# A change to a kernel

A Trainium2 kernel in raw Bass for eight cores. Each change is traced through the code before it is run; then its result is given, and at the end why.

## The inputs

From the reference program:

~~~python
kernel_name = 'mk_seq_postln_d1_jaxref_1024_dd55cb'
def setup_inputs(seed: int = 0):
    np.random.seed(seed)
    _w = jnp.asarray
    def _L0_attn_setup():
        import jax, jax.numpy as jnp
        import numpy as np
        B, S, HID = (2, 2048, 1024)
        NH, NKV, D = (16, 4, 64)
        SCALE = 1.0 / np.sqrt(D).astype(np.float32)
        SOFTCAP = 30.0
        WINDOW = 1024
        NEG = -1e+30
        key = jax.random.key(seed)
        kx, kq, kk, kv, ko = jax.random.split(key, 5)
        std = 0.02
        return {'x': jax.random.normal(kx, (B, S, HID), jnp.float32), 'Wq': jax.random.normal(kq, (NH * D, HID), jnp.float32) * std, 'Wk': jax.random.normal(kk, (NKV * D, HID), jnp.float32) * std, 'Wv': jax.random.normal(kv, (NKV * D, HID), jnp.float32) * std, 'Wo': jax.random.normal(ko, (HID, NH * D), jnp.float32) * std}
    _L0_attn_in = _L0_attn_setup()
    def _L0_ffn_setup():
        import jax, jax.numpy as jnp
        import numpy as np
        EPS = 1e-05
        def _quantize(W):
            gamma = jnp.mean(jnp.abs(W))
            return jnp.clip(jnp.round(W / (gamma + EPS)), -1.0, 1.0)
        key = jax.random.key(seed)
        k_x, k_w1, k_b1, k_w2, k_b2 = jax.random.split(key, 5)
        n_embd = 1024
        d_ff = 4 * n_embd
        B, S = (4, 4096)
        bound1 = 1.0 / np.sqrt(n_embd)
        bound2 = 1.0 / np.sqrt(d_ff)
        x = jax.random.normal(k_x, (B, S, n_embd), dtype=jnp.float32)
        W1 = jax.random.uniform(k_w1, (d_ff, n_embd), jnp.float32, -bound1, bound1)
        b1 = jax.random.uniform(k_b1, (d_ff,), jnp.float32, -bound1, bound1)
        W2 = jax.random.uniform(k_w2, (n_embd, d_ff), jnp.float32, -bound2, bound2)
        b2 = jax.random.uniform(k_b2, (n_embd,), jnp.float32, -bound2, bound2)
        return {'x': x, 'W1': W1, 'b1': b1, 'W2': W2, 'b2': b2}
    _L0_ffn_in = _L0_ffn_setup()
    _d = {
        "L0_attn_x": _L0_attn_in["x"],
        "L0_attn_Wq": _L0_attn_in["Wq"],
        "L0_attn_Wk": _L0_attn_in["Wk"],
        "L0_attn_Wv": _L0_attn_in["Wv"],
        "L0_attn_Wo": _L0_attn_in["Wo"],
        "L0_ffn_W1": _L0_ffn_in["W1"],
        "L0_ffn_b1": _L0_ffn_in["b1"],
        "L0_ffn_W2": _L0_ffn_in["W2"],
        "L0_ffn_b2": _L0_ffn_in["b2"],
    }
    _x0 = _d["L0_attn_x"]
    _d["L0_attn_x"] = jax.random.normal(jax.random.fold_in(jax.random.key(seed), 1), (4, 4096, 1024), dtype=_x0.dtype)
    del _x0
    return _d
~~~

## The kernel

This version passes the check below. Parts that the changes do not touch are left out, as marked.

~~~python
import numpy as np
import ml_dtypes
from contextlib import ExitStack
import concourse.bass as bass
import concourse.mybir as mybir
from concourse.bass_utils import run_bass_kernel_spmd
F32 = mybir.dt.float32
BF16 = mybir.dt.bfloat16
FP8 = mybir.dt.float8e4
I16 = mybir.dt.int16
AF = mybir.ActivationFunctionType
ALU = mybir.AluOpType
AX = mybir.AxisListType
NEG = -1.0e30
ROUND = 12582912.0
B, S, DM = 4, 4096, 1024
NH, NKV, HD = 16, 4, 64
WINDOW = 1024
QTOK = 2048
CTX = 3072
DCH = DM // 128
NCB = CTX // 512
NBLK = QTOK // 512
NREL = 9
CTXCH = CTX // 128
DFF = 4096
NFC = DFF // 128
EPS = 1e-5
QCNT = float(DM * DFF)
NUNIT = 32
NTILE = NUNIT * NREL
NCHUNK = NTILE // 3
NSLOT = 129
NRING = 6
NPASS = 64
def spread(slots, first, per, items):
    for n, item in enumerate(items):
        slots[first + int(n / per)].append(item)
def f1_items(k):
    return [("f1", k, fc) for fc in range(NFC)]
def f2_items(k, lo, hi):
    return [("f2", k, dc * 4 + q) for dc in range(lo, hi) for q in range(4)]
def wo_items(k):
    return [("wo", k, hc) for hc in range(DCH)]
def k_item(cb, p):
    return ("k", cb, p)
def v_items(cb):
    return [("v", cb, 0), ("v", cb, 1)]
def q_items(cb, half):
    return [("q", cb, half * 4 + j) for j in range(4)]
# ... lines 51 to 54 left out
PROLOGUE = (q_items(2, 0) + [("k", 0, 0), ("s", 0, 0), ("s", 1, 0)] + v_items(0)
            + [("s", 2, 0), ("s", 3, 0), ("k", 1, 0), ("s", 4, 0)])
SQRT_OF = {("st1", 0): 0, ("st1", 1): 1, ("st2", 0): 2, ("st1", 2): 3, ("st2", 1): 4,
           ("st1", 3): 5, ("st2", 2): 6, ("st2", 3): 7}
def plan():
    fill = [[] for _ in range(NSLOT)]
    spread(fill, 0, 2, [k_item(2, 0)] + v_items(1) + v_items(2))
    spread(fill, 3, 1.67,
           [k_item(0, 1), k_item(1, 1), k_item(2, 1)] + q_items(2, 1)
           + [k_item(3, 0)] + v_items(3) + q_items(3, 0) + [k_item(3, 1)] + q_items(3, 1)
           + [k_item(4, 0)] + v_items(4) + q_items(4, 0) + [k_item(4, 1)]
           + [k_item(5, 0)] + v_items(5) + q_items(5, 0) + [k_item(5, 1)])
    fill[15].append(("gam", 0, 0))
    spread(fill, 24, 2,
           q_items(4, 1)[:2] + wo_items(0) + q_items(4, 1)[2:]
           + [("st1", 0, 0), ("st1", 0, 1)] + q_items(5, 1))
    spread(fill, 34, 2, f1_items(0))
    fill[46].append(("gam", 1, 0))
    first = f2_items(0, 0, 1)
    for dc in range(1, 4):
        first += wo_items(1)[3 * dc - 3:3 * dc] + f2_items(0, dc, dc + 1)
    first += f2_items(0, 4, 5) + [("st1", 1, 0), ("st1", 1, 1)] + f2_items(0, 5, 8)
    spread(fill, 50, 2.2, first)
    spread(fill, 69, 3.3,
           f1_items(1)[:6] + [("st2", 0, 0), ("st2", 0, 1)] + f1_items(1)[6:]
           + f2_items(1, 0, 1) + wo_items(2) + f2_items(1, 1, 4)
           + [("st1", 2, 0), ("st1", 2, 1)] + f2_items(1, 4, 8))
    late = (f1_items(2)[:6] + [("st2", 1, 0), ("st2", 1, 1)] + f1_items(2)[6:]
            + f2_items(2, 0, 1) + wo_items(3) + f2_items(2, 1, 4)
            + [("st1", 3, 0), ("st1", 3, 1)] + f2_items(2, 4, 8)
            + f1_items(3)[:6] + [("st2", 2, 0), ("st2", 2, 1)] + f1_items(3)[6:]
            + f2_items(3, 0, 8) + [("st2", 3, 0), ("st2", 3, 1)])
    spread(fill, 92, 4, late)
    where = {item: c for c in range(NSLOT) for item in fill[c]}
    aux = [[] for _ in range(NSLOT)]
    spread(aux, 2, 2.5, [("gamma", i, 0) for i in range(32)])
    aux[15].append(("thr", 0, 0))
    spread(aux, 16, 2.2, [("quant", i, 0) for i in range(26)])
    spread(aux, 33, 2, [("quant", i, 0) for i in range(26, 32)])
    spread(aux, 19, 1.5, [("gamma", i, 0) for i in range(32, 41)])
    spread(aux, 34, 2, [("gamma", i, 0) for i in range(41, NPASS)])
    aux[46].append(("thr", 1, 0))
    spread(aux, 46, 2.3, [("quant", i, 0) for i in range(32, NPASS)])
    sqrt_at = {}
    for k in range(NBLK):
        spread(aux, where[("wo", k, DCH - 1)], 4, [("cast1", k, dc) for dc in range(DCH)])
        c = where[("st1", k, 1)] + (1 if k < 3 else 0)
        sqrt_at[c] = SQRT_OF[("st1", k)]
        spread(aux, c + 1, 4, [("norm1", k, dc) for dc in range(DCH)])
        c = where[("st2", k, 1)] + (1 if k < 3 else 0)
        sqrt_at[c] = SQRT_OF[("st2", k)]
        aux[c + (1 if k < 3 else 0)].append(("rstd2", k, 0))
    return fill, aux, sqrt_at
FILL, AUX, SQRT_AT = plan()
WHERE = {item: c for c in range(NSLOT) for item in FILL[c]}
AUX_AT = {task: c for c in range(NSLOT) for task in AUX[c]}
def group_table():
    groups, scalar_n, vector_n = {}, 0, 0
    order = [(item, "v") for item in PROLOGUE if item[0] != "s"]
    for c in range(NSLOT):
        for pos, item in enumerate(FILL[c]):
            order.append((item, "s" if item[0] == "f1" and pos in (0, 2) else "v"))
    n = 0
    for item, who in order:
        if item[0] == "f2" and item[2] % 4:
# ... lines 120 to 129 left out
GROUP = group_table()
BY_INDEX = {v[0]: v for v in GROUP.values()}
# ... lines 132 to 134 left out
        for kind, k, j in FILL[c]:
# ... lines 136 to 146 left out
            last[tiles[key]] = GROUP[(kind, k, j)][0]
    return tiles, last
TILES, TILE_LAST = tile_table()
def sync_order():
    at = {GROUP[item][0]: c for item, c in WHERE.items()}
    free = max(WHERE[("k", 5, 1)], WHERE[("q", 5, 3)]) + 1
    loads = []
    for i in range(NPASS):
        loads.append((AUX_AT[("gamma", i - 4, 0)] if i >= 4 else -1, "gamma", i, 0))
    for (kind, k, t), m in TILES.items():
        key = at[TILE_LAST[m - NRING]] if m >= NRING else free
        if k == 0 and kind != "wo":
            key = max(key, AUX_AT[("quant", (0 if kind == "f1" else 32) + 2 * t + 1, 0)])
        loads.append((key, kind, k, t))
    loads.append((8, "x", 0, 0))
    loads.append((AUX_AT[("gamma", NPASS - 1, 0)] + 1, "x", 1, 0))
    loads.append((WHERE[("wo", 2, 0)] - 2, "x", 2, 0))
    loads.append((WHERE[("wo", 3, 0)] - 2, "x", 3, 0))
    return sorted(loads, key=lambda load: load[0])
SEMS = ("consts", "lds", "vrl", "bl", "gwk", "gwv", "gwq0", "gwq1", "xb0", "xb1", "xb2", "xb3", "wos",
        "qin0", "qin1", "qin2", "qin3", "q1red", "gpart", "thr", "vch",
        "qld0", "qld1", "qld2", "qm", "q2cmp", "qout0", "qout1",
        "score", "tanh", "expd", "pv", "normd", "g", "ga", "gd",
        "w0", "w1", "w2", "w3", "w4", "w5", "xl0", "xl1",
        "cast1", "cast2", "var", "sqd", "rs1", "rs2", "x2b", "gch", "ln2o", "ln2v", "ost0", "ost1", "ost3")
def build_nc():
    nc = bass.Bass("TRN2", target_bir_lowering=False)
    xP = nc.dram_tensor("xP", [NCB, 128, DCH * 512], F32, kind="ExternalInput").ap()
    wqP = nc.dram_tensor("wqP", [2, 128, DCH * 512], F32, kind="ExternalInput").ap()
    wkP = nc.dram_tensor("wkP", [128, DCH * 256], F32, kind="ExternalInput").ap()
    wvP = nc.dram_tensor("wvP", [128, DCH * 256], F32, kind="ExternalInput").ap()
    woP = nc.dram_tensor("woP", [DCH, 128, DCH * 128], F32, kind="ExternalInput").ap()
    w1P = nc.dram_tensor("w1P", [32, 128, 1024], F32, kind="ExternalInput").ap()
    w2P = nc.dram_tensor("w2P", [32, 128, 1024], F32, kind="ExternalInput").ap()
    b1c = nc.dram_tensor("b1c", [128, NFC], F32, kind="ExternalInput").ap()
    b2c = nc.dram_tensor("b2c", [128, DCH], F32, kind="ExternalInput").ap()
    trimask = nc.dram_tensor("trimask", [128, 1024], BF16, kind="ExternalInput").ap()
    identin = nc.dram_tensor("identin", [128, 128], BF16, kind="ExternalInput").ap()
    validrep = nc.dram_tensor("validrep", [128, CTXCH * 64], BF16, kind="ExternalInput").ap()
    outP = nc.dram_tensor("outP", [NBLK, 128, DCH * 512], F32, kind="ExternalOutput").ap()
    wob = nc.dram_tensor("wob", [DCH, 128, DCH * 128], BF16).ap()
    w1q = nc.dram_tensor("w1q", [16, 128, 2048], FP8).ap()
    w2q = nc.dram_tensor("w2q", [16, 128, 2048], FP8).ap()
    es = ExitStack()
    with es:
        sem = {name: es.enter_context(nc.semaphore(name)) for name in SEMS}
        sb = lambda name, shape, dt: es.enter_context(nc.sbuf_tensor(name, shape, dt))
        ps = lambda name, shape: es.enter_context(nc.psum_tensor(name, shape, F32))
        tri_sb = sb("tri_sb", [128, 1024], BF16)
        id_sb = sb("id_sb", [128, 128], BF16)
        b1_sb = sb("b1_sb", [128, NFC], F32)
        b2_sb = sb("b2_sb", [128, DCH], F32)
# ... lines 199 to 201 left out
        gpart = sb("gpart", [128, 32], F32)
        gsum = sb("gsum", [128, 2], F32)
        inv = sb("inv", [128, 2], F32)
        cm30 = sb("cm30", [128, 1], F32)
        KT = sb("KT", [128, 2 * CTX], BF16)
        Vv = sb("Vv", [128, CTXCH * 256], BF16)
        vrep = sb("vrep", [128, CTXCH * 64], BF16)
        QT = sb("QT", [128, NBLK * DCH * 512], BF16)
# ... lines 210 to 214 left out
        mean1 = sb("mean1", [128, 512], F32)
        rstd1 = sb("rstd1", [128, 512], F32)
        mean2 = sb("mean2", [128, 512], F32)
        rstd2 = sb("rstd2", [128, 512], F32)
        var_sb = sb("var_sb", [128, 512], F32)
        sig_sb = sb("sig_sb", [128, 512], F32)
        qld = [sb(f"qld{i}", [128, 1024], F32) for i in range(3)]
        qint = [q[:].bitcast(I16).rearrange("p (n two) -> p n two", two=2)[:, :, 0] for q in qld]
        qout = [sb(f"qout{i}", [128, 1024], FP8) for i in range(2)]
        with ExitStack() as early:
            sbe = lambda name, shape, dt: early.enter_context(nc.sbuf_tensor(name, shape, dt))
            qin = [sbe(f"qin{i}", [128, 1024], F32) for i in range(4)]
# ... lines 227 to 241 left out
        x2 = [x2a, x2b_t]
# ... lines 243 to 248 left out
        def g_done(item):
            return GROUP[item][0] + 1
        def weight(tile, fc_or_dc):
            return ring8[TILES[tile] % NRING][:, fc_or_dc * 128:(fc_or_dc + 1) * 128]
        def p_sync(sync):
            def load_tile(kind, k, t):
# ... lines 255 to 263 left out
                else:
                    item = t if kind == "f1" else 16 + t
                    if k == 0:
                        sync.wait_ge(sem["qout0"], 16 * (item + 1))
                        sync.wait_ge(sem["qout1"], 16 * (item + 1))
                    dst, src = ring8[m % NRING][:, :], (w1q if kind == "f1" else w2q)[t]
                sync.dma_start(dst, src).then_inc(sem[f"w{m % NRING}"], 16)
            def x_load(k):
                if k >= 2:
                    sync.wait_ge(sem[f"ost{k % 2}"], 16 * (k // 2))
                if k == 1:
                    sync.wait_ge(sem["q1red"], NPASS)
                sync.dma_start(x2[k % 2][:, :], xP[k + 2]).then_inc(sem[f"xl{k % 2}"], 16)
            def gamma_load(i):
                if i >= 4:
                    sync.wait_ge(sem["q1red"], i - 3)
                src = w1P[i] if i < 32 else w2P[i - 32]
                sync.dma_start(qin[i % 4][:, :], src).then_inc(sem[f"qin{i % 4}"], 16)
            sync.dma_start(id_sb[:, :], identin).then_inc(sem["lds"], 16)
            sync.dma_start(tri_sb[:, :], trimask).then_inc(sem["lds"], 16)
            sync.wait_ge(sem["gwk"], 16)
            sync.dma_start(vrep[:, :], validrep).then_inc(sem["vrl"], 16)
            sync.wait_ge(sem["gwv"], 16)
            sync.dma_start(b1_sb[:, :], b1c).then_inc(sem["bl"], 16)
            sync.dma_start(b2_sb[:, :], b2c).then_inc(sem["bl"], 16)
            sync.wait_ge(sem["xb2"], 16)
            for _, kind, a, b in sync_order():
                if kind == "gamma":
                    gamma_load(a)
                elif kind == "x":
                    x_load(a)
                else:
                    load_tile(kind, a, b)
# ... lines 297 to 303 left out
        def p_gpsimd(gpsimd):
            ch = [0]
            def chain(ins):
                ins.then_inc(sem["gch"], 1)
                ch[0] += 1
                gpsimd.wait_ge(sem["gch"], ch[0])
            def xb_load(cb):
                buf, count = xbuf_of[cb]
                if cb == 4:
                    gpsimd.wait_ge(sem["g"], g_done(("k", 0, 1)))
                elif cb == 5:
                    gpsimd.wait_ge(sem["g"], g_done(("k", 1, 1)))
                gpsimd.dma_start(xb[buf][:, :], xP[cb]).then_inc(sem[f"xb{buf}"], 16)
            gpsimd.dma_start(wq_h[0][:, :], wqP[0]).then_inc(sem["gwq0"], 16)
            xb_load(2)
            gpsimd.dma_start(wk_bf[:, :], wkP).then_inc(sem["gwk"], 16)
            xb_load(0)
            gpsimd.dma_start(wv_bf[:, :], wvP).then_inc(sem["gwv"], 16)
            xb_load(1)
            gpsimd.dma_start(wq_h[1][:, :], wqP[1]).then_inc(sem["gwq1"], 16)
            for cb in (3, 4, 5):
                xb_load(cb)
            for hc in range(DCH):
                gpsimd.dma_start(wob[hc], woP[hc]).then_inc(sem["wos"], 16)
            def quant_load(i):
                src = w1P[i] if i < 32 else w2P[i - 32]
                gpsimd.dma_start(qld[i % 3][:, :], src).then_inc(sem[f"qld{i % 3}"], 16)
            def quant_store(i):
                dst = (w1q if i < 32 else w2q)[(i % 32) // 2][:, (i % 2) * 1024:(i % 2 + 1) * 1024]
                gpsimd.dma_start(dst, qout[i % 2][:, :]).then_inc(sem[f"qout{i % 2}"], 16)
            gpsimd.wait_ge(sem["q1red"], 24)
            for i in range(3):
                quant_load(i)
            for i in range(NPASS):
                w = i // 32
                if i % 32 == 0:
                    gpsimd.wait_ge(sem["thr"], w + 1)
                gpsimd.wait_ge(sem[f"qld{i % 3}"], 16 * (i // 3 + 1))
                gpsimd.tensor_scalar(qld[i % 3][:, :], qld[i % 3][:, :], inv[:, w:w + 1], ROUND,
                                     ALU.mult, ALU.add).then_inc(sem["qm"], 1)
                if i >= 1:
                    gpsimd.wait_ge(sem["q2cmp"], i)
                    quant_store(i - 1)
                    if i + 2 < NPASS:
                        quant_load(i + 2)
            gpsimd.wait_ge(sem["q2cmp"], NPASS)
            quant_store(NPASS - 1)
            def ln2_out(k):
                gpsimd.wait_ge(sem["rs2"], k + 1)
                xk = x2[k % 2]
                for dc in range(DCH if k < 3 else 4):
                    c = slice(dc * 512, (dc + 1) * 512)
                    chain(gpsimd.tensor_tensor(xk[:, c], xk[:, c], mean2[:, :], ALU.subtract))
                    gpsimd.tensor_tensor(xk[:, c], xk[:, c], rstd2[:, :], ALU.mult
                                         ).then_inc(sem["ln2o"], 1)
                    if k == 3:
                        gpsimd.wait_ge(sem["ln2o"], k * DCH + dc + 1)
                        gpsimd.dma_start(outP[k][:, c], xk[:, c]).then_inc(sem["ost1"], 16)
                if k < 3:
                    gpsimd.wait_ge(sem["ln2o"], (k + 1) * DCH)
                    gpsimd.dma_start(outP[k], xk[:, :]).then_inc(sem[f"ost{k % 2}"], 16)
            for k in range(NBLK):
                ln2_out(k)
        def p_tensor(tensor):
            def bank(item):
                n = GROUP[item][0]
                if n >= 2:
                    _, who, count = BY_INDEX[n - 2]
                    tensor.wait_ge(sem["ga" if who == "s" else "gd"], count)
                return gps[n % 2]
            def evacuated(item):
                _, who, count = GROUP[item]
                tensor.wait_ge(sem["ga" if who == "s" else "gd"], count)
# ... lines 377 to 380 left out
            def tile_in(tile):
                m = TILES[tile]
                tensor.wait_ge(sem[f"w{m % NRING}"], 16 * (m // NRING + 1))
# ... lines 384 to 394 left out
                tensor.wait_ge(sem["gwv"], 16)
# ... lines 396 to 415 left out
                tile_in(("wo", k, hc))
# ... lines 417 to 430 left out
                s = sem["cast1" if kind == "st1" else "cast2"]
# ... lines 432 to 439 left out
            def ffn1(k, fc):
                tile = ("f1", k, fc // 2)
                tile_in(tile)
                if fc == 0:
                    tensor.wait_ge(sem["x2b"], DCH * (k + 1))
                out = bank(("f1", k, fc))
                for dc in range(DCH):
                    mm = tensor.matmul(out[:, :], weight(tile, (fc % 2) * 8 + dc), QT_r[:, k, dc, :],
                                       start=(dc == 0), stop=(dc == DCH - 1))
                mm.then_inc(sem["g"], 1)
            def ffn2(k, j):
# ... lines 451 to 508 left out
            def pv(c):
# ... lines 510 to 514 left out
                P = Pst[c % 2]
# ... lines 516 to 557 left out
        def p_scalar(scalar):
            def relu(it):
                _, k, fc = it
                n = GROUP[it][0]
                scalar.wait_ge(sem["g"], n + 1)
                scalar.activation(hT[:, fc * 512:(fc + 1) * 512], gps[n % 2][:, :], AF.Relu,
                                  bias=b1_sb[:, fc:fc + 1], scale=1.0).then_inc(sem["ga"], 1)
            def sigma(n):
                scalar.wait_ge(sem["var"], n + 1)
                if n >= 1:
                    scalar.wait_ge(sem["rs1"], sum(1 for key, m in SQRT_OF.items() if m < n and key[0] == "st1"))
                    scalar.wait_ge(sem["rs2"], sum(1 for key, m in SQRT_OF.items() if m < n and key[0] == "st2"))
                scalar.activation(sig_sb[:, :], var_sb[:, :], AF.Sqrt).then_inc(sem["sqd"], 1)
            def tanh(T):
                scalar.wait_ge(sem["score"], T + 1)
                if T % 3 == 0 and T >= 3:
                    scalar.wait_ge(sem["expd"], T // 3)
                scalar.activation(Tst[:, (T % 3) * 1024:(T % 3 + 1) * 1024], spsP[T % 2][:, :],
                                  AF.Tanh, scale=1.0 / 240.0).then_inc(sem["tanh"], 1)
            scalar.wait_ge(sem["consts"], 1)
            scalar.wait_ge(sem["bl"], 16 * 2)
            for c in range(NSLOT):
                if c < NCHUNK:
                    for T in range(3 * c, 3 * c + 3):
                        tanh(T)
                if c >= 1 and len(FILL[c - 1]) > 2 and FILL[c - 1][2][0] == "f1":
                    relu(FILL[c - 1][2])
                if c < NCHUNK:
                    scalar.wait_ge(sem["tanh"], 3 * c + 3)
                    if c >= 2:
                        scalar.wait_ge(sem["pv"], c - 1)
                    scalar.activation(Pst[c % 2][:, :], Tst[:, :], AF.Exp, bias=cm30[:, :],
                                      scale=30.0).then_inc(sem["expd"], 1)
                if FILL[c] and FILL[c][0][0] == "f1":
                    relu(FILL[c][0])
                if c in SQRT_AT:
                    sigma(SQRT_AT[c])
        def p_vector(vector):
            ch = [0]
            def chain(ins):
                ins.then_inc(sem["vch"], 1)
                ch[0] += 1
                vector.wait_ge(sem["vch"], ch[0])
# ... lines 601 to 612 left out
            def gamma_reduce(i):
                vector.wait_ge(sem[f"qin{i % 4}"], 16 * (i // 4 + 1))
                vector.tensor_reduce(
                    qred[:, (i % 32) * 8:(i % 32) * 8 + 8], qin[i % 4][:].rearrange("p (a x) -> p a x", a=8),
                    AX.X, ALU.add, apply_absolute_value=True).then_inc(sem["q1red"], 1)
            def gamma_parts(w):
                vector.wait_ge(sem["q1red"], 32 * (w + 1))
                vector.tensor_reduce(
                    gpart[:, w * 16:(w + 1) * 16],
                    qred[:, :].rearrange("p (a x) -> p a x", a=16),
                    AX.X, ALU.add).then_inc(sem["gpart"], 1)
            def thresholds(w):
                chain(vector.tensor_scalar(gsum[:, w:w + 1], gsum[:, w:w + 1], 1.0 / QCNT, EPS,
                                           ALU.mult, ALU.add))
                vector.reciprocal(inv[:, w:w + 1], gsum[:, w:w + 1]).then_inc(sem["thr"], 1)
            def quantize(i):
                vector.wait_ge(sem["qm"], i + 1)
                if i >= 2:
                    vector.wait_ge(sem[f"qout{i % 2}"], 16 * (i // 2))
                vector.tensor_scalar(qout[i % 2][:, :], qint[i % 3], 1.0, -1.0, ALU.min, ALU.max,
                                     saturate=False).then_inc(sem["q2cmp"], 1)
            def cast1(k, dc):
                xk = x2[k % 2]
                c = slice(dc * 512, (dc + 1) * 512)
                if dc == 0:
                    vector.wait_ge(sem["gd"], GROUP[("wo", k, DCH - 1)][2])
                chain(vector.tensor_copy(QT_r[:, k, dc, :], xk[:, c]))
                vector.tensor_tensor(sq1[:, c], QT_r[:, k, dc, :], QT_r[:, k, dc, :], ALU.mult
                                     ).then_inc(sem["cast1"], 1)
            def cast2(k, dc):
                xk = x2[k % 2]
                c = slice(dc * 512, (dc + 1) * 512)
                vector.wait_ge(sem["gd"], GROUP[("f2", k, dc * 4)][2])
                chain(vector.tensor_copy(QT_r[:, k, dc, :], xk[:, c]))
                vector.tensor_tensor(sq2[:, c], QT_r[:, k, dc, :], QT_r[:, k, dc, :], ALU.mult
                                     ).then_inc(sem["cast2"], 1)
            def norm1(k, dc):
                xk = x2[k % 2]
                c = slice(dc * 512, (dc + 1) * 512)
                if dc == 0:
                    vector.wait_ge(sem["sqd"], SQRT_OF[("st1", k)] + 1)
                    vector.reciprocal(rstd1[:, :], sig_sb[:, :]).then_inc(sem["rs1"], 1)
                chain(vector.tensor_tensor(xk[:, c], xk[:, c], mean1[:, :], ALU.subtract))
                if dc == 0:
                    vector.wait_ge(sem["rs1"], k + 1)
                chain(vector.tensor_tensor(xk[:, c], xk[:, c], rstd1[:, :], ALU.mult))
                vector.tensor_copy(QT_r[:, k, dc, :], xk[:, c]).then_inc(sem["x2b"], 1)
            def rstd_2(k):
                vector.wait_ge(sem["sqd"], SQRT_OF[("st2", k)] + 1)
                vector.reciprocal(rstd2[:, :], sig_sb[:, :]).then_inc(sem["rs2"], 1)
                if k < 3:
                    return
                vector.wait_ge(sem["rs2"], k + 1)
# ... lines 666 to 671 left out
            def evacuate(it):
                kind, k, j = it
                n = GROUP[it][0]
                src = gps[n % 2]
                if kind == "f2" and j % 4 != 3:
                    return
                vector.wait_ge(sem["g"], n + 1)
                if kind == "k":
                    vector.tensor_copy(KT[:, j * CTX + k * 512: j * CTX + k * 512 + 512], src[:, :]
                                       ).then_inc(sem["gd"], 1)
                elif kind == "v":
                    vector.tensor_copy(Vv[:, (k * 4 + 2 * j) * 256: (k * 4 + 2 * j) * 256 + 512],
                                       src[:, :]).then_inc(sem["gd"], 1)
                elif kind == "q":
                    vector.tensor_copy(QT_r[:, k - 2, j, :], src[:, :]).then_inc(sem["gd"], 1)
                elif kind == "wo":
                    if j == 0:
                        vector.wait_ge(sem[f"xl{k % 2}"], 16 * (k // 2 + 1))
                    xs = x2[k % 2][:, j * 512:(j + 1) * 512]
                    vector.tensor_tensor(xs, src[:, :], xs, ALU.add).then_inc(sem["gd"], 1)
                elif kind == "gam":
                    vector.tensor_reduce(
                        gsum[:, k:k + 1], src[:, 0:16], AX.X, ALU.add).then_inc(sem["gd"], 1)
                    vector.wait_ge(sem["gd"], GROUP[it][2])
                elif kind == "f1":
                    vector.tensor_scalar(hT[:, j * 512:(j + 1) * 512], src[:, :],
                                         b1_sb[:, j:j + 1], 0.0, ALU.add, ALU.max
                                         ).then_inc(sem["gd"], 1)
                elif kind == "f2":
                    dc = j // 4
                    xs = x2[k % 2][:, dc * 512:(dc + 1) * 512]
                    vector.scalar_tensor_tensor(xs, src[:, :], b2_sb[:, dc:dc + 1], xs,
                                                ALU.add, ALU.add).then_inc(sem["gd"], 1)
                    cast2(k, dc)
                else:
                    mean = mean1 if kind == "st1" else mean2
                    if j == 0:
                        if kind == "st2" and k >= 1:
                            vector.wait_ge(sem["ln2o"], DCH * k)
                        vector.tensor_single_scalar(mean[:, :], src[:, :], 1.0 / DM, ALU.mult
                                                    ).then_inc(sem["gd"], 1)
                        vector.wait_ge(sem["gd"], GROUP[it][2])
                    else:
                        m = SQRT_OF[(kind, k)]
                        if m >= 1:
                            vector.wait_ge(sem["sqd"], m)
                        chain(vector.tensor_tensor(var_sb[:, :], mean[:, :], mean[:, :], ALU.mult))
                        vector.scalar_tensor_tensor(var_sb[:, :], src[:, :], 1.0 / DM, var_sb[:, :],
                                                    ALU.mult, ALU.subtract).then_inc(sem["gd"], 1)
                        vector.wait_ge(sem["gd"], GROUP[it][2])
                        vector.tensor_scalar(var_sb[:, :], var_sb[:, :], 0.0, EPS, ALU.max, ALU.add
                                             ).then_inc(sem["var"], 1)
            def side_work(task):
                kind, k, j = task
                if kind == "gamma":
                    gamma_reduce(k)
                elif kind == "thr":
                    thresholds(k)
                elif kind == "quant":
                    quantize(k)
                elif kind == "cast1":
                    cast1(k, j)
                elif kind == "norm1":
                    norm1(k, j)
                else:
                    rstd_2(k)
# ... lines 738 to 740 left out
            for it in PROLOGUE:
                if it[0] != "s":
                    evacuate(it)
            vector.wait_ge(sem["bl"], 16 * 2)
            for c in range(NSLOT):
                for w in range(2):
                    if ("gam", w, 0) in FILL[c]:
                        gamma_parts(w)
                tasks = list(AUX[c])
                evac = [it for it in FILL[c][:2] if GROUP[it][1] == "v"]
                if c % 3 and tasks and evac and tasks[0][0] in ("gamma", "quant"):
                    side_work(tasks.pop(0))
                for n, it in enumerate(evac):
                    evacuate(it)
                    if n == 0 and len(evac) == 2 and tasks and tasks[0][0] in ("gamma", "quant"):
                        side_work(tasks.pop(0))
                if c % 3 == 2 and c < NCHUNK:
                    normalize(c // 3)
                for it in FILL[c][2:]:
                    if GROUP[it][1] == "v":
                        evacuate(it)
                for task in tasks:
                    side_work(task)
        with nc.Block() as blk:
            blk.sync(p_sync)
# ... lines 766 to 770 left out
_NC = None
def _get_nc():
    global _NC
    if _NC is None:
        _NC = build_nc()
    return _NC
def _rows(a, lead):
    return a.reshape(lead, 128, -1).transpose(1, 0, 2)
def _host_inputs(inputs):
# ... lines 780 to 783 left out
    wo = np.asarray(inputs["L0_attn_Wo"], dtype=np.float32)
# ... lines 785 to 798 left out
    w1P = np.ascontiguousarray(
        w1.T.reshape(DCH, 128, NFC, 128).transpose(2, 1, 0, 3).reshape(32, 128, 1024))
    w2P = np.ascontiguousarray(
        w2.T.reshape(4, 8, 128, DCH, 128).transpose(3, 0, 2, 1, 4).reshape(32, 128, 1024))
    b1c = np.ascontiguousarray(b1.reshape(NFC, 128).T)
    b2c = np.ascontiguousarray(b2.reshape(DCH, 128).T)
# ... lines 805 to 808 left out
    trim = np.ascontiguousarray(
        np.concatenate([np.tile(m0, (1, 4)), np.tile(m8, (1, 4))],
# ... lines 811 to 818 left out
        xc = np.zeros((CTX, DM), dtype=np.float32)
# ... lines 820 to 845 left out
~~~

## The check

Each version is built for the chip and then run in the instruction-level simulator with its race detector on. The run must end, and the outputs must be finite and agree with the reference within bounds. A version can fail by a data race, a semaphore race, a deadlock, NaN or inf, wrong values, a read of memory that it has not written, or a refusal by the build. The simulator fills memory that was never written with NaN and refuses most reads of bytes that still belong to an earlier tile.

## Change 1, to the kernel above

~~~diff
--- before.py
+++ after.py
@@ -7,7 +7,6 @@
 F32 = mybir.dt.float32
 BF16 = mybir.dt.bfloat16
 FP8 = mybir.dt.float8e4
-I16 = mybir.dt.int16
 AF = mybir.ActivationFunctionType
 ALU = mybir.AluOpType
 AX = mybir.AxisListType
@@ -33,6 +32,7 @@
 NSLOT = 129
 NRING = 6
 NPASS = 64
+NQO = 2
 def spread(slots, first, per, items):
     for n, item in enumerate(items):
         slots[first + int(n / per)].append(item)
@@ -56,20 +56,21 @@
             + [("s", 2, 0), ("s", 3, 0), ("k", 1, 0), ("s", 4, 0)])
 SQRT_OF = {("st1", 0): 0, ("st1", 1): 1, ("st2", 0): 2, ("st1", 2): 3, ("st2", 1): 4,
            ("st1", 3): 5, ("st2", 2): 6, ("st2", 3): 7}
+COST = {"gamma": 1.25, "cast1": 0.95, "rstd1": 3.4, "norm1": 1.25}
+ROOM = (3.8, 3.8, 1.3)
 def plan():
     fill = [[] for _ in range(NSLOT)]
     spread(fill, 0, 2, [k_item(2, 0)] + v_items(1) + v_items(2))
-    spread(fill, 3, 1.67,
+    spread(fill, 3, 1.63,
            [k_item(0, 1), k_item(1, 1), k_item(2, 1)] + q_items(2, 1)
-           + [k_item(3, 0)] + v_items(3) + q_items(3, 0) + [k_item(3, 1)] + q_items(3, 1)
+           + [k_item(3, 0)] + v_items(3) + q_items(3, 0) + [k_item(3, 1)]
            + [k_item(4, 0)] + v_items(4) + q_items(4, 0) + [k_item(4, 1)]
-           + [k_item(5, 0)] + v_items(5) + q_items(5, 0) + [k_item(5, 1)])
-    fill[15].append(("gam", 0, 0))
-    spread(fill, 24, 2,
-           q_items(4, 1)[:2] + wo_items(0) + q_items(4, 1)[2:]
-           + [("st1", 0, 0), ("st1", 0, 1)] + q_items(5, 1))
+           + [k_item(5, 0)] + v_items(5) + q_items(5, 0) + [k_item(5, 1)] + q_items(3, 1))
+    fill[16].append(("gam", 0, 0))
+    spread(fill, 25, 2, wo_items(0) + q_items(4, 1)[:2] + [("st1", 0, 0), ("st1", 0, 1)]
+           + q_items(4, 1)[2:] + q_items(5, 1))
     spread(fill, 34, 2, f1_items(0))
-    fill[46].append(("gam", 1, 0))
+    fill[43].append(("gam", 1, 0))
     first = f2_items(0, 0, 1)
     for dc in range(1, 4):
         first += wo_items(1)[3 * dc - 3:3 * dc] + f2_items(0, dc, dc + 1)
@@ -87,23 +88,33 @@
     spread(fill, 92, 4, late)
     where = {item: c for c in range(NSLOT) for item in fill[c]}
     aux = [[] for _ in range(NSLOT)]
-    spread(aux, 2, 2.5, [("gamma", i, 0) for i in range(32)])
-    aux[15].append(("thr", 0, 0))
-    spread(aux, 16, 2.2, [("quant", i, 0) for i in range(26)])
-    spread(aux, 33, 2, [("quant", i, 0) for i in range(26, 32)])
-    spread(aux, 19, 1.5, [("gamma", i, 0) for i in range(32, 41)])
-    spread(aux, 34, 2, [("gamma", i, 0) for i in range(41, NPASS)])
-    aux[46].append(("thr", 1, 0))
-    spread(aux, 46, 2.3, [("quant", i, 0) for i in range(32, NPASS)])
+    used = [0.0] * NSLOT
+    def pack(first, tasks, share=1.0, over=0.0):
+        c = first
+        for task in tasks:
+            while used[c] + COST[task[0]] > share * ROOM[c % 3] + over and c < NSLOT - 1:
+                c += 1
+            aux[c].append(task)
+            used[c] += COST[task[0]]
     sqrt_at = {}
     for k in range(NBLK):
-        spread(aux, where[("wo", k, DCH - 1)], 4, [("cast1", k, dc) for dc in range(DCH)])
-        c = where[("st1", k, 1)] + (1 if k < 3 else 0)
+        c = where[("wo", k, DCH - 1)]
+        pack(c, [("cast1", k, dc) for dc in range(DCH)], 1.0, 5.0)
+        c = where[("st1", k, 1)] + 1
         sqrt_at[c] = SQRT_OF[("st1", k)]
-        spread(aux, c + 1, 4, [("norm1", k, dc) for dc in range(DCH)])
+        pack(c, [("rstd1", k, 0)], 1.0, 3.5)
+        pack(c + 1, [("norm1", k, dc) for dc in range(DCH)], 1.0, 4.0)
         c = where[("st2", k, 1)] + (1 if k < 3 else 0)
         sqrt_at[c] = SQRT_OF[("st2", k)]
         aux[c + (1 if k < 3 else 0)].append(("rstd2", k, 0))
+    pack(2, [("gamma", i, 0) for i in range(32)])
+    aux[16].append(("thr", 0, 0))
+    for n, i in enumerate(range(32, 46)):
+        pack(18 + n, [("gamma", i, 0)])
+    pack(33, [("gamma", i, 0) for i in range(46, NPASS)])
+    assert max(c for c in range(NSLOT) if ("gamma", 31, 0) in aux[c]) < 16
+    assert max(c for c in range(NSLOT) if ("gamma", 63, 0) in aux[c]) < 43
+    aux[43].append(("thr", 1, 0))
     return fill, aux, sqrt_at
 FILL, AUX, SQRT_AT = plan()
 WHERE = {item: c for c in range(NSLOT) for item in FILL[c]}
@@ -113,7 +124,8 @@
     order = [(item, "v") for item in PROLOGUE if item[0] != "s"]
     for c in range(NSLOT):
         for pos, item in enumerate(FILL[c]):
-            order.append((item, "s" if item[0] == "f1" and pos in (0, 2) else "v"))
+            few = len(FILL[c]) < 3
+            order.append((item, "s" if item[0] == "f1" and pos in (0, 2) and not few else "v"))
     n = 0
     for item, who in order:
         if item[0] == "f2" and item[2] % 4:
@@ -147,16 +159,18 @@
             last[tiles[key]] = GROUP[(kind, k, j)][0]
     return tiles, last
 TILES, TILE_LAST = tile_table()
+QUANT_AT = ([15 + n * 2 // 3 for n in range(32)] + [43 + n * 2 // 3 for n in range(32)])
 def sync_order():
     at = {GROUP[item][0]: c for item, c in WHERE.items()}
     free = max(WHERE[("k", 5, 1)], WHERE[("q", 5, 3)]) + 1
     loads = []
     for i in range(NPASS):
         loads.append((AUX_AT[("gamma", i - 4, 0)] if i >= 4 else -1, "gamma", i, 0))
+        loads.append((QUANT_AT[max(i - 3, 0)], "quant", i, 0))
     for (kind, k, t), m in TILES.items():
         key = at[TILE_LAST[m - NRING]] if m >= NRING else free
         if k == 0 and kind != "wo":
-            key = max(key, AUX_AT[("quant", (0 if kind == "f1" else 32) + 2 * t + 1, 0)])
+            key = max(key, QUANT_AT[(0 if kind == "f1" else 32) + 2 * t + 1] + 1)
         loads.append((key, kind, k, t))
     loads.append((8, "x", 0, 0))
     loads.append((AUX_AT[("gamma", NPASS - 1, 0)] + 1, "x", 1, 0))
@@ -165,7 +179,7 @@
     return sorted(loads, key=lambda load: load[0])
 SEMS = ("consts", "lds", "vrl", "bl", "gwk", "gwv", "gwq0", "gwq1", "xb0", "xb1", "xb2", "xb3", "wos",
         "qin0", "qin1", "qin2", "qin3", "q1red", "gpart", "thr", "vch",
-        "qld0", "qld1", "qld2", "qm", "q2cmp", "qout0", "qout1",
+        "qld0", "qld1", "qld2", "q2cmp", "qout0", "qout1", "xc",
         "score", "tanh", "expd", "pv", "normd", "g", "ga", "gd",
         "w0", "w1", "w2", "w3", "w4", "w5", "xl0", "xl1",
         "cast1", "cast2", "var", "sqd", "rs1", "rs2", "x2b", "gch", "ln2o", "ln2v", "ost0", "ost1", "ost3")
@@ -202,6 +216,8 @@
         gpart = sb("gpart", [128, 32], F32)
         gsum = sb("gsum", [128, 2], F32)
         inv = sb("inv", [128, 2], F32)
+        lim = sb("lim", [128, 2], F32)
+        nlim = sb("nlim", [128, 2], F32)
         cm30 = sb("cm30", [128, 1], F32)
         KT = sb("KT", [128, 2 * CTX], BF16)
         Vv = sb("Vv", [128, CTXCH * 256], BF16)
@@ -217,10 +233,9 @@
         mean2 = sb("mean2", [128, 512], F32)
         rstd2 = sb("rstd2", [128, 512], F32)
         var_sb = sb("var_sb", [128, 512], F32)
-        sig_sb = sb("sig_sb", [128, 512], F32)
+        sig_sb = var_sb
         qld = [sb(f"qld{i}", [128, 1024], F32) for i in range(3)]
-        qint = [q[:].bitcast(I16).rearrange("p (n two) -> p n two", two=2)[:, :, 0] for q in qld]
-        qout = [sb(f"qout{i}", [128, 1024], FP8) for i in range(2)]
+        qout = [sb(f"qout{i}", [128, 1024], BF16) for i in range(NQO)]
         with ExitStack() as early:
             sbe = lambda name, shape, dt: early.enter_context(nc.sbuf_tensor(name, shape, dt))
             qin = [sbe(f"qin{i}", [128, 1024], F32) for i in range(4)]
@@ -264,8 +279,8 @@
                 else:
                     item = t if kind == "f1" else 16 + t
                     if k == 0:
-                        sync.wait_ge(sem["qout0"], 16 * (item + 1))
-                        sync.wait_ge(sem["qout1"], 16 * (item + 1))
+                        for n in (2 * item, 2 * item + 1):
+                            sync.wait_ge(sem[f"qout{n % NQO}"], 16 * (n // NQO + 1))
                     dst, src = ring8[m % NRING][:, :], (w1q if kind == "f1" else w2q)[t]
                 sync.dma_start(dst, src).then_inc(sem[f"w{m % NRING}"], 16)
             def x_load(k):
@@ -279,17 +294,25 @@
                     sync.wait_ge(sem["q1red"], i - 3)
                 src = w1P[i] if i < 32 else w2P[i - 32]
                 sync.dma_start(qin[i % 4][:, :], src).then_inc(sem[f"qin{i % 4}"], 16)
+            def quant_load(i):
+                if i == 0:
+                    sync.wait_ge(sem["q1red"], 28)
+                if i >= 3:
+                    sync.wait_ge(sem["q2cmp"], i - 2)
+                src = w1P[i] if i < 32 else w2P[i - 32]
+                sync.dma_start(qld[i % 3][:, :], src).then_inc(sem[f"qld{i % 3}"], 16)
             sync.dma_start(id_sb[:, :], identin).then_inc(sem["lds"], 16)
             sync.dma_start(tri_sb[:, :], trimask).then_inc(sem["lds"], 16)
+            sync.dma_start(b1_sb[:, :], b1c).then_inc(sem["bl"], 16)
+            sync.dma_start(b2_sb[:, :], b2c).then_inc(sem["bl"], 16)
             sync.wait_ge(sem["gwk"], 16)
             sync.dma_start(vrep[:, :], validrep).then_inc(sem["vrl"], 16)
-            sync.wait_ge(sem["gwv"], 16)
-            sync.dma_start(b1_sb[:, :], b1c).then_inc(sem["bl"], 16)
-            sync.dma_start(b2_sb[:, :], b2c).then_inc(sem["bl"], 16)
             sync.wait_ge(sem["xb2"], 16)
             for _, kind, a, b in sync_order():
                 if kind == "gamma":
                     gamma_load(a)
+                elif kind == "quant":
+                    quant_load(a)
                 elif kind == "x":
                     x_load(a)
                 else:
@@ -311,8 +334,10 @@
                 buf, count = xbuf_of[cb]
                 if cb == 4:
                     gpsimd.wait_ge(sem["g"], g_done(("k", 0, 1)))
+                    gpsimd.wait_ge(sem["q1red"], 6)
                 elif cb == 5:
                     gpsimd.wait_ge(sem["g"], g_done(("k", 1, 1)))
+                    gpsimd.wait_ge(sem["q1red"], 14)
                 gpsimd.dma_start(xb[buf][:, :], xP[cb]).then_inc(sem[f"xb{buf}"], 16)
             gpsimd.dma_start(wq_h[0][:, :], wqP[0]).then_inc(sem["gwq0"], 16)
             xb_load(2)
@@ -324,30 +349,30 @@
             for cb in (3, 4, 5):
                 xb_load(cb)
             for hc in range(DCH):
+                gpsimd.wait_ge(sem["q1red"], 20 + hc)
                 gpsimd.dma_start(wob[hc], woP[hc]).then_inc(sem["wos"], 16)
-            def quant_load(i):
-                src = w1P[i] if i < 32 else w2P[i - 32]
-                gpsimd.dma_start(qld[i % 3][:, :], src).then_inc(sem[f"qld{i % 3}"], 16)
-            def quant_store(i):
-                dst = (w1q if i < 32 else w2q)[(i % 32) // 2][:, (i % 2) * 1024:(i % 2 + 1) * 1024]
-                gpsimd.dma_start(dst, qout[i % 2][:, :]).then_inc(sem[f"qout{i % 2}"], 16)
-            gpsimd.wait_ge(sem["q1red"], 24)
-            for i in range(3):
-                quant_load(i)
-            for i in range(NPASS):
+            def quantize(i):
                 w = i // 32
                 if i % 32 == 0:
                     gpsimd.wait_ge(sem["thr"], w + 1)
                 gpsimd.wait_ge(sem[f"qld{i % 3}"], 16 * (i // 3 + 1))
-                gpsimd.tensor_scalar(qld[i % 3][:, :], qld[i % 3][:, :], inv[:, w:w + 1], ROUND,
-                                     ALU.mult, ALU.add).then_inc(sem["qm"], 1)
-                if i >= 1:
-                    gpsimd.wait_ge(sem["q2cmp"], i)
-                    quant_store(i - 1)
-                    if i + 2 < NPASS:
-                        quant_load(i + 2)
-            gpsimd.wait_ge(sem["q2cmp"], NPASS)
-            quant_store(NPASS - 1)
+                q = qld[i % 3][:, :]
+                chain(gpsimd.tensor_scalar(q, q, lim[:, w:w + 1], nlim[:, w:w + 1], ALU.min, ALU.max))
+                chain(gpsimd.tensor_scalar(q, q, inv[:, w:w + 1], ROUND, ALU.mult, ALU.add))
+                if i >= NQO:
+                    gpsimd.wait_ge(sem[f"qout{i % NQO}"], 16 * (i // NQO))
+                gpsimd.tensor_scalar(qout[i % NQO][:, :], q, -ROUND, 1.0, ALU.add, ALU.mult
+                                     ).then_inc(sem["q2cmp"], 1)
+                gpsimd.wait_ge(sem["q2cmp"], i + 1)
+                dst = (w1q if i < 32 else w2q)[(i % 32) // 2][:, (i % 2) * 1024:(i % 2 + 1) * 1024]
+                gpsimd.dma_start(dst, qout[i % NQO][:, :]).then_inc(sem[f"qout{i % NQO}"], 16)
+            def ln1_center(k):
+                gpsimd.wait_ge(sem["gd"], GROUP[("st1", k, 0)][2])
+                xk = x2[k % 2]
+                for dc in range(DCH):
+                    c = slice(dc * 512, (dc + 1) * 512)
+                    gpsimd.tensor_tensor(xk[:, c], xk[:, c], mean1[:, :], ALU.subtract
+                                         ).then_inc(sem["xc"], 1)
             def ln2_out(k):
                 gpsimd.wait_ge(sem["rs2"], k + 1)
                 xk = x2[k % 2]
@@ -362,8 +387,17 @@
                 if k < 3:
                     gpsimd.wait_ge(sem["ln2o"], (k + 1) * DCH)
                     gpsimd.dma_start(outP[k], xk[:, :]).then_inc(sem[f"ost{k % 2}"], 16)
-            for k in range(NBLK):
-                ln2_out(k)
+            for i in range(NPASS):
+                quantize(i)
+                if i == 23:
+                    ln1_center(0)
+            ln1_center(1)
+            ln2_out(0)
+            ln1_center(2)
+            ln2_out(1)
+            ln1_center(3)
+            ln2_out(2)
+            ln2_out(3)
         def p_tensor(tensor):
             def bank(item):
                 n = GROUP[item][0]
@@ -440,10 +474,10 @@
             def ffn1(k, fc):
                 tile = ("f1", k, fc // 2)
                 tile_in(tile)
-                if fc == 0:
-                    tensor.wait_ge(sem["x2b"], DCH * (k + 1))
                 out = bank(("f1", k, fc))
                 for dc in range(DCH):
+                    if fc == 0:
+                        tensor.wait_ge(sem["x2b"], DCH * k + dc + 1)
                     mm = tensor.matmul(out[:, :], weight(tile, (fc % 2) * 8 + dc), QT_r[:, k, dc, :],
                                        start=(dc == 0), stop=(dc == DCH - 1))
                 mm.then_inc(sem["g"], 1)
@@ -559,14 +593,12 @@
             def relu(it):
                 _, k, fc = it
                 n = GROUP[it][0]
+                scalar.wait_ge(sem["bl"], 16 * 2)
                 scalar.wait_ge(sem["g"], n + 1)
                 scalar.activation(hT[:, fc * 512:(fc + 1) * 512], gps[n % 2][:, :], AF.Relu,
                                   bias=b1_sb[:, fc:fc + 1], scale=1.0).then_inc(sem["ga"], 1)
             def sigma(n):
                 scalar.wait_ge(sem["var"], n + 1)
-                if n >= 1:
-                    scalar.wait_ge(sem["rs1"], sum(1 for key, m in SQRT_OF.items() if m < n and key[0] == "st1"))
-                    scalar.wait_ge(sem["rs2"], sum(1 for key, m in SQRT_OF.items() if m < n and key[0] == "st2"))
                 scalar.activation(sig_sb[:, :], var_sb[:, :], AF.Sqrt).then_inc(sem["sqd"], 1)
             def tanh(T):
                 scalar.wait_ge(sem["score"], T + 1)
@@ -575,12 +607,11 @@
                 scalar.activation(Tst[:, (T % 3) * 1024:(T % 3 + 1) * 1024], spsP[T % 2][:, :],
                                   AF.Tanh, scale=1.0 / 240.0).then_inc(sem["tanh"], 1)
             scalar.wait_ge(sem["consts"], 1)
-            scalar.wait_ge(sem["bl"], 16 * 2)
             for c in range(NSLOT):
                 if c < NCHUNK:
                     for T in range(3 * c, 3 * c + 3):
                         tanh(T)
-                if c >= 1 and len(FILL[c - 1]) > 2 and FILL[c - 1][2][0] == "f1":
+                if c >= 1 and len(FILL[c - 1]) > 2 and GROUP[FILL[c - 1][2]][1] == "s":
                     relu(FILL[c - 1][2])
                 if c < NCHUNK:
                     scalar.wait_ge(sem["tanh"], 3 * c + 3)
@@ -588,7 +619,7 @@
                         scalar.wait_ge(sem["pv"], c - 1)
                     scalar.activation(Pst[c % 2][:, :], Tst[:, :], AF.Exp, bias=cm30[:, :],
                                       scale=30.0).then_inc(sem["expd"], 1)
-                if FILL[c] and FILL[c][0][0] == "f1":
+                if FILL[c] and GROUP[FILL[c][0]][1] == "s":
                     relu(FILL[c][0])
                 if c in SQRT_AT:
                     sigma(SQRT_AT[c])
@@ -622,15 +653,10 @@
                     qred[:, :].rearrange("p (a x) -> p a x", a=16),
                     AX.X, ALU.add).then_inc(sem["gpart"], 1)
             def thresholds(w):
-                chain(vector.tensor_scalar(gsum[:, w:w + 1], gsum[:, w:w + 1], 1.0 / QCNT, EPS,
+                chain(vector.tensor_scalar(lim[:, w:w + 1], gsum[:, w:w + 1], 1.0 / QCNT, EPS,
                                            ALU.mult, ALU.add))
-                vector.reciprocal(inv[:, w:w + 1], gsum[:, w:w + 1]).then_inc(sem["thr"], 1)
-            def quantize(i):
-                vector.wait_ge(sem["qm"], i + 1)
-                if i >= 2:
-                    vector.wait_ge(sem[f"qout{i % 2}"], 16 * (i // 2))
-                vector.tensor_scalar(qout[i % 2][:, :], qint[i % 3], 1.0, -1.0, ALU.min, ALU.max,
-                                     saturate=False).then_inc(sem["q2cmp"], 1)
+                vector.tensor_single_scalar(nlim[:, w:w + 1], lim[:, w:w + 1], -1.0, ALU.mult)
+                vector.reciprocal(inv[:, w:w + 1], lim[:, w:w + 1]).then_inc(sem["thr"], 1)
             def cast1(k, dc):
                 xk = x2[k % 2]
                 c = slice(dc * 512, (dc + 1) * 512)
@@ -646,15 +672,15 @@
                 chain(vector.tensor_copy(QT_r[:, k, dc, :], xk[:, c]))
                 vector.tensor_tensor(sq2[:, c], QT_r[:, k, dc, :], QT_r[:, k, dc, :], ALU.mult
                                      ).then_inc(sem["cast2"], 1)
+            def rstd_1(k):
+                vector.wait_ge(sem["sqd"], SQRT_OF[("st1", k)] + 1)
+                vector.reciprocal(rstd1[:, :], sig_sb[:, :]).then_inc(sem["rs1"], 1)
             def norm1(k, dc):
                 xk = x2[k % 2]
                 c = slice(dc * 512, (dc + 1) * 512)
                 if dc == 0:
-                    vector.wait_ge(sem["sqd"], SQRT_OF[("st1", k)] + 1)
-                    vector.reciprocal(rstd1[:, :], sig_sb[:, :]).then_inc(sem["rs1"], 1)
-                chain(vector.tensor_tensor(xk[:, c], xk[:, c], mean1[:, :], ALU.subtract))
-                if dc == 0:
                     vector.wait_ge(sem["rs1"], k + 1)
+                vector.wait_ge(sem["xc"], DCH * k + dc + 1)
                 chain(vector.tensor_tensor(xk[:, c], xk[:, c], rstd1[:, :], ALU.mult))
                 vector.tensor_copy(QT_r[:, k, dc, :], xk[:, c]).then_inc(sem["x2b"], 1)
             def rstd_2(k):
@@ -694,6 +720,7 @@
                         gsum[:, k:k + 1], src[:, 0:16], AX.X, ALU.add).then_inc(sem["gd"], 1)
                     vector.wait_ge(sem["gd"], GROUP[it][2])
                 elif kind == "f1":
+                    vector.wait_ge(sem["bl"], 16 * 2)
                     vector.tensor_scalar(hT[:, j * 512:(j + 1) * 512], src[:, :],
                                          b1_sb[:, j:j + 1], 0.0, ALU.add, ALU.max
                                          ).then_inc(sem["gd"], 1)
@@ -714,7 +741,10 @@
                     else:
                         m = SQRT_OF[(kind, k)]
                         if m >= 1:
-                            vector.wait_ge(sem["sqd"], m)
+                            vector.wait_ge(sem["rs1"], sum(1 for key, o in SQRT_OF.items()
+                                                           if o < m and key[0] == "st1"))
+                            vector.wait_ge(sem["rs2"], sum(1 for key, o in SQRT_OF.items()
+                                                           if o < m and key[0] == "st2"))
                         chain(vector.tensor_tensor(var_sb[:, :], mean[:, :], mean[:, :], ALU.mult))
                         vector.scalar_tensor_tensor(var_sb[:, :], src[:, :], 1.0 / DM, var_sb[:, :],
                                                     ALU.mult, ALU.subtract).then_inc(sem["gd"], 1)
@@ -727,8 +757,8 @@
                     gamma_reduce(k)
                 elif kind == "thr":
                     thresholds(k)
-                elif kind == "quant":
-                    quantize(k)
+                elif kind == "rstd1":
+                    rstd_1(k)
                 elif kind == "cast1":
                     cast1(k, j)
                 elif kind == "norm1":
@@ -741,25 +771,22 @@
             for it in PROLOGUE:
                 if it[0] != "s":
                     evacuate(it)
-            vector.wait_ge(sem["bl"], 16 * 2)
             for c in range(NSLOT):
                 for w in range(2):
                     if ("gam", w, 0) in FILL[c]:
                         gamma_parts(w)
-                tasks = list(AUX[c])
-                evac = [it for it in FILL[c][:2] if GROUP[it][1] == "v"]
-                if c % 3 and tasks and evac and tasks[0][0] in ("gamma", "quant"):
-                    side_work(tasks.pop(0))
-                for n, it in enumerate(evac):
-                    evacuate(it)
-                    if n == 0 and len(evac) == 2 and tasks and tasks[0][0] in ("gamma", "quant"):
-                        side_work(tasks.pop(0))
+                for it in FILL[c][:2]:
+                    if GROUP[it][1] == "v":
+                        evacuate(it)
+                first = 1 if c % 3 == 2 and AUX[c] and AUX[c][0][0] == "gamma" else 0
+                for task in AUX[c][:first]:
+                    side_work(task)
                 if c % 3 == 2 and c < NCHUNK:
                     normalize(c // 3)
                 for it in FILL[c][2:]:
                     if GROUP[it][1] == "v":
                         evacuate(it)
-                for task in tasks:
+                for task in AUX[c][first:]:
                     side_work(task)
         with nc.Block() as blk:
             blk.sync(p_sync)
~~~

### Trace

1. Hunks in order.
- `I16` removed; `NQO = 2`, `COST` and `ROOM` added.
- `plan()`: `spread(fill, 3, 1.63, ...)` puts `q_items(3, 1)` last; `wo_items(0)` at 25; `gam` at 16 and 43; `pack` places `gamma`, `cast1`, `rstd1`, `norm1`; `quant` leaves `AUX`.
- `group_table`: an `f1` goes to Scalar only in a slot of three or more items.
- `QUANT_AT` and `quant` entries in `sync_order`.
- `SEMS`: `qm` out, `xc` in. `lim`, `nlim` added; `sig_sb = var_sb`; `qout` BF16.
- sync: `quant_load` moved here, `bl` loads earlier.
- gpsimd: `q1red` throttles, three-op `quantize`, `ln1_center`, new tail order.
- tensor: `x2b` wait per `dc`. scalar: `bl` wait moved into `relu`, `rs` waits dropped from `sigma`.
- vector: `thresholds`, `rstd_1`, `norm1`, `var_sb` waits, slot order.

2. Gamma packing. Cost 1.25 against room 3.8, 3.8, 1.3 gives 3, 3, 1 per three slots. Slot 2 holds gamma 0, slot 3 holds 1-3, slot 4 holds 4-6, slot 5 holds 7; then slot 13 holds 25-27, slot 14 holds 28, slot 15 holds 29-31. The first assert holds (15 < 16). Gammas 32-41 take slots 18-27. `cast1(0)` fills slot 28 with 7.6, so 42 and 43 land in 29 and 44 in 30. Slot 31 has `rstd1`, slots 32 and 33 four `norm1` each, so 45 moves to 34 with 46 and 47. Then 35:48, 36:49-51, 37:52-54, 38:55, 39:56-58, 40:59-61, 41:62, 42:63. The second assert holds (42 < 43).

3. Can sync block on `quant_load(3)` before a gamma that `thr` needs? `QUANT_AT[0]` is 15, so quant loads 0-4 have key 15, and load 3 waits `q2cmp` 1, hence `thr` in slot 16. Gamma 31's load has the slot of gamma 27 as key, 13. Gamma 33 has key 15 behind quant 3, but it is needed in slot 19 only. In the second half, `quant_load(35)` has key 43 and waits for `thr` 2; gamma 63's load has key 40. No cycle.

4. `ln1_center(0)` stands after `quantize(23)` and waits for `("st1", 0, 0)`, which is item 10 of the spread from 25, slot 30. `quant_load(27)` waits `q2cmp` 25, which lies beyond it; its key is `QUANT_AT[24]` = 31. The `wo(0)` tiles have keys 22 and 25, and gammas needed by slot 30 have smaller keys. `f1` tile 12 needs quantize 25 and has key at least 32. That circle stays open.

5. Tile keys against uses: `f1` tile t is used in slot 34+t; the quant part of its key runs from 16 to 36 for t=15. `f2` tile 15 has key 64 and is used by slot 68; tile 10 has 58 and is used in 63. `quant_load(63)` has key `QUANT_AT[60]` = 61, so quantize 63 can finish before vector's slot 65 waits `xc` for `norm1(1)`. `ln1_center(1)` waits slot 62.

6. GpSimd's tail: `ln1_center(1)` slot 62, `ln2_out(0)` slot 73, `ln1_center(2)` slot 86, `ln2_out(1)` slot 95, `ln1_center(3)` slot 106, `ln2_out(2)` slot 114, `ln2_out(3)` slot 127. The order ascends. `x_load(2)` waits `ost0` at key 78, after slot 73; `x_load(3)` waits `ost1` at key 99, after 95. Neither is waited for backwards.

7. `sig_sb = var_sb`: can a new variance overwrite a sigma still to be read? The j=1 branch now waits `rs1` and `rs2` for all smaller m. Slots of st j=1: m0 30, m1 63, m2 71, m3 86, m4 93, m5 106, m6 112, m7 127. Reciprocals: `rstd1` in 31, 64, 87, 107; `rstd2` in 73, 95, 114, 127. Each needed one stands earlier in vector's program: m3 needs `rstd2(0)` at 73, m6 needs `rstd1(3)` at 107. Scalar's sqrt waits `var`, and the reciprocal waits `sqd`. The dropped waits in `sigma` follow through `var`.

8. `rstd1` shares a slot with its sqrt (31). Vector does the slot's evacuations before it, and Scalar reaches `sigma(0)` after the slot's exp, needing `pv` 30, which covers earlier chunks only. The lines of `scores` and the loop order on tensor are left out; the printed evacuations do not stand behind the wait.

9. `ln1_center` against vector on `xk` and `mean1`. It waits `gd` of `("st1", k, 0)`, later than the `wo` adds and the chained `cast1` reads. `norm1` waits `xc` at `DCH * k + dc + 1` before the multiply. The next `mean1` write (62, 86, 106) follows `norm1(k-1, 7)`, which waited all eight. The other block's `f2` adds go to the other parity of `x2`. Ordered.

10. `quantize`: i=0 waits `thr` 1 and `qld0` 16; both in-place operations go through `chain`, and the third increments `q2cmp`. i=2 waits `qout0` 16, the store of 0. i=63 waits `qout1` 16*31, the store of 61. `quant_load(63)` waits `q2cmp` 61, which is quantize(60) done on `qld0`. The store casts BF16 to FP8; the Trainium skill's DMA page ties a cast to GpSimd, the issuer here. Min/max against lim, then scaling and adding ROUND, gives -1, 0, 1 as rounding then clipping does.

11. `nlim` is written with no increment. Who orders GpSimd's read? The next Vector instruction, `reciprocal`, carries `thr`; the Trainium skill's PSUM page calls VectorE's queue strict FIFO. The vector page warns about a same-engine read with no wait, but `reciprocal` reads `lim`, which `chain` covers. GpSimd's read waits for the completion of the later instruction. This is the thinnest ordering in the change.

12. `q_items(3, 1)` moves to slots 22-23 while `k(5, 1)` is in 21. Its x block needs its buffer longer; blocks 4 and 5 are loaded behind `k(0, 1)` and `k(1, 1)`, which previously overlapped with live block 3 too. Overlays and `unit` are left out, so the verdict does not rest on them. The former plan put `q(2, 1)` in slots 4-6, consistent with half 1 being used late in a block; block 1 starts at 24.

13. `f1` engines: slots 34-49 hold two items except 43, so `few` sends them to Vector; slot 43's first goes to Scalar. Both sides test `GROUP[...][1]`. `norm1` finishes in 33, 66, 89, 109, before `f1(k, 0)` in 34, 69, 92, 111.

14. `bl`: both loads are waited at 32 in `relu` and the vector `f1` branch. `f2` reads `b2_sb` after vector's `f1` of slot 34. The `q1red` throttles 6, 14 and 20-27 fall by slot 13; `x` blocks 4 and 5 are used about slots 12 and 17, with gammas 5 and 13 in slots 4 and 7.

15. Space: `sig_sb` gives back 2048 bytes, `qout` takes 2 * 1024 more, and `lim` and `nlim` take 8 each. Growth is 16 bytes per partition before padding.

16. Forecast: no cycle, race or wrong value follows from the printed lines. The riskiest new access is GpSimd's read of `nlim`, closed by `reciprocal(...).then_inc(sem["thr"], 1)` behind it on Vector; the remaining doubt is in hidden overlays. A pass is expected.

Verdict before the run: it passes the check (chance of passing: 77 in 100).

### Result

The version passed the check. It also gave the right result on a Trainium2 chip.

## Why change 1 passed

A near version failed with a data race:

~~~text
PsumBankConflict: PSUM bank conflict (core 0): DVE READ(gps1) and the earlier Activation READ(gps1) both use PSUM bank 7, partitions 0-31, and nothing orders them: the earlier instruction is Activation instruction #142 and engine DVE is only synchronized with Activation instructions through #140.
Prior Instruction I-9208 : ACT Activation out=[dt.bfloat16@hT_set:[[16384, 128], [1, 512]]] in=[dt.float32@gps1_set:[[512, 128], [1, 512]], dt.float32@b1_sb_set:[[32, 128], [1, 1]], 1, 0] func=ActivationFunctionType.Relu  update:S[ga]++1
[cut]
~~~

From that version to this one:

~~~diff
--- before.py
+++ after.py
@@ -612,5 +612,5 @@
                     for T in range(3 * c, 3 * c + 3):
                         tanh(T)
-                if c >= 1 and len(FILL[c - 1]) > 2 and FILL[c - 1][2][0] == "f1":
+                if c >= 1 and len(FILL[c - 1]) > 2 and GROUP[FILL[c - 1][2]][1] == "s":
                     relu(FILL[c - 1][2])
                 if c < NCHUNK:
@@ -620,5 +620,5 @@
                     scalar.activation(Pst[c % 2][:, :], Tst[:, :], AF.Exp, bias=cm30[:, :],
                                       scale=30.0).then_inc(sem["expd"], 1)
-                if FILL[c] and FILL[c][0][0] == "f1":
+                if FILL[c] and GROUP[FILL[c][0]][1] == "s":
                     relu(FILL[c][0])
                 if c in SQRT_AT:
~~~

The easiest place to break was the `f1` evacuation. With `few`, `group_table` gives the first `f1` of a two-item slot to "v". In slots 34-49 that applies everywhere but 43, where `gam` makes a third item, so to 15 groups. Vector's list follows `GROUP[it][1] == "v"`. Scalar must follow the same table, and `if FILL[c] and GROUP[FILL[c][0]][1] == "s":` makes it do so.

The near version tested `FILL[c][0][0] == "f1"`, so Scalar also ran `relu` on groups that Vector evacuates. Apart from the bias load (`bl`), both engines wait only `g` at n + 1, and nothing orders one after the other. The message shows this: an Activation Relu reading gps1 into hT, and a DVE read of gps1, both in bank 7. Slots 0-33 give 136 tanh and exp instructions plus one sqrt, and slot 34 adds four, so Activation #142, counted from one, is likely the relu of `("f1", 0, 0)`.

The deciding rule is in the message and in the Trainium skill's PSUM page: two engines may not touch one bank and quadrant unordered, reads against reads included. By that page the near version risks a collision on a chip (not run).

The trace in hindsight. The forecast was right. Step 13 decided it: it found the two-item slots, the exception 43, and that both engines test `GROUP`, though it did not spell out the double evacuation that this prevents.

Step 2 is false in "42 and 43 land in 29": 42 fills slot 29 to 1.25 of 1.3, so 43 goes to 30 with 44. The asserts still hold.

Step 4's `wo(0)` key 25 and step 12's x buffers and block start rest on left-out lines; step 8 leaves tensor's order unseen. The pass shows no fault from these or from step 11's read of `nlim`, as far as the detector goes, but does not confirm the numbers; the correct chip run supports the values only.

To carry over. When a change alters which engine evacuates a PSUM group, check that every engine's loop picks its groups from the same assignment table; a leftover test by item kind makes two engines read one bank with nothing ordering them.
